# A change to a kernel

A Trainium2 kernel in raw Bass. Each change is traced through the code before it is run; then its result is given, and at the end why.

## The inputs

From the reference program:

~~~python
kernel_name = 'mk_dlrm_tower_d1_rec_r8_8b2009'
~~~

The reference program's inputs, by name, type and shape:

~~~text
dense_ctx: float32 [2048, 16]
ids: int32 [2048, 39]
tbl_0: float32 [12500, 64]
tbl_1: float32 [1000, 64]
tbl_2: float32 [1000, 64]
tbl_3: float32 [125000, 64]
tbl_4: float32 [12500, 64]
tbl_5: float32 [125000, 64]
tbl_6: float32 [1250, 64]
tbl_7: float32 [1000, 64]
tbl_8: float32 [1000, 64]
tbl_9: float32 [1000, 64]
tbl_10: float32 [125000, 64]
tbl_11: float32 [1250, 64]
tbl_12: float32 [1250, 64]
tbl_13: float32 [1250, 64]
tbl_14: float32 [1000, 64]
tbl_15: float32 [1000, 64]
tbl_16: float32 [1000, 64]
tbl_17: float32 [1250, 64]
tbl_18: float32 [1250, 64]
tbl_19: float32 [12500, 64]
tbl_20: float32 [1250, 64]
tbl_21: float32 [1250, 64]
tbl_22: float32 [1000, 64]
tbl_23: float32 [1000, 64]
tbl_24: float32 [1250, 64]
tbl_25: float32 [1250, 64]
tbl_26: float32 [1000, 64]
tbl_27: float32 [12500, 64]
tbl_28: float32 [1250, 64]
tbl_29: float32 [1000, 64]
tbl_30: float32 [1250, 64]
tbl_31: float32 [12500, 64]
tbl_32: float32 [12500, 64]
tbl_33: float32 [1250, 64]
tbl_34: float32 [1250, 64]
tbl_35: float32 [12500, 64]
tbl_36: float32 [1000, 64]
tbl_37: float32 [1000, 64]
tbl_38: float32 [1250, 64]
W_top1: float32 [144, 512]
b_top1: float32 [512]
W_top2: float32 [512, 256]
b_top2: float32 [256]
W_top3: float32 [256, 1]
L0_rec_inner_w: float32 [128, 39]
~~~

## The kernel

This version passes the check below.

~~~python
from contextlib import ExitStack
import concourse.bass as bass
from concourse import mybir
F32 = mybir.dt.float32
BF16 = mybir.dt.bfloat16
FP16 = mybir.dt.float16
I32 = mybir.dt.int32
ALU = mybir.AluOpType
ACT = mybir.ActivationFunctionType
AX = mybir.AxisListType
P = 128
PARTS = 3
BANK = 512
CHUNK_E = 8
QUARTERS = 4
ROWS = 125
SELECTED = 14
AHEAD = 10
MADE_AHEAD = 2
HIGH_AT, LOW_AT = 1, 2
LAYER1_AT, LAYER2_AT, LAYER3_AT = 2, 4, 6
def field_order(vocab):
    by_size = sorted(range(len(vocab)), key=lambda f: (vocab[f], f))
    return by_size[:SELECTED] + sorted(by_size[SELECTED:])
def at_least(engine, sem, value):
    if not (isinstance(value, int) and value <= 0):
        engine.wait_ge(sem, value)
def dlrm_tower(nc, ids, ids_by_field, tables, w_inner, dense, w1z, w1d, b1, w2, b2, w3, out):
    B, F = ids.shape
    E = tables[0].shape[1]
    U = w_inner.shape[1]
    KD = dense.shape[0]
    H1 = w1z.shape[1]
    H2 = w2.shape[1]
    M1, M2 = H1 // P, H2 // P
    TILES = B // P
    PAIRS = TILES // 2
    PB = 2 * P
    K = PARTS * F
    CHUNKS = E // CHUNK_E
    CCOLS = CHUNK_E * P
    CQ = CHUNKS // QUARTERS
    EQ = E // QUARTERS
    NS = SELECTED
    NG = F - NS
    GROUPS = NS // 2
    blocks = [tables[j].shape[0] // ROWS for j in range(NS)]
    C = blocks[0]
    assert U == P and K <= P and B % PB == 0 and M1 * PB == 2 * BANK and M2 * PB == BANK
    assert all(tables[j].shape[0] % ROWS == 0 and tables[j].shape[0] <= 2048 for j in range(NS))
    assert all(c == C for c in blocks) and GROUPS == CHUNKS - 1
    with ExitStack() as ctx:
        def sb(name, shape, dt):
            return ctx.enter_context(nc.sbuf_tensor(name, shape, dt))
        def sem(name):
            return ctx.enter_context(nc.semaphore(name))
        def sems(name, n=2):
            return [sem(f"{name}{k}") for k in range(n)]
        scratch = nc.dram_tensor("ids_fp16", [TILES, NS, P], FP16, kind="Internal").ap()
        idx = sb("idx", [P, 2, F], I32)
        emb = sb("emb", [P, 2, NG, E], F32)
        split = sb("split", [P, 2, E, P], BF16)
        moved = sb("moved", [P, 2, E, P], BF16)
        squares = sb("squares", [U, 2, EQ + 1, P], F32)
        table_parts = sb("table_parts", [ROWS, NS, C, PARTS, E], BF16)
        ids_all = sb("ids_all", [P, 2, NS, P], FP16)
        row_int = sb("row_int", [ROWS, C], I32)
        row_of = sb("row_of", [ROWS, C, P], FP16)
        onehot = sb("onehot", [ROWS, 4, 2, C, P], BF16)
        z = sb("z", [U, PB], F32)
        w_rep = sb("w_rep", [K, U], F32)
        w_parts = sb("w_parts", [K, PARTS, U], BF16)
        w1z_sb = sb("w1z_sb", [U, H1], F32)
        w1d_sb = sb("w1d_sb", [KD, H1], F32)
        w2_sb = sb("w2_sb", [P, M1, H2], F32)
        w3_sb = sb("w3_sb", [P, M2], F32)
        b1_sb = sb("b1_sb", [P, M1], F32)
        b2_sb = sb("b2_sb", [P, M2], F32)
        dense_sb = sb("dense_sb", [KD, B], F32)
        h1 = sb("h1", [P, M1, PB], F32)
        h2 = sb("h2", [P, M2, PB], F32)
        y_sb = sb("y_sb", [1, B], F32)
        stage = moved[0:ROWS, :, :, :].rearrange("p k e b -> p (k e b)").bitcast(F32)[:, 0:NS * C * E].rearrange(
            "p (j c e) -> p j c e", j=NS, c=C)
        ids_int = split[0:NS, 0, :, :].rearrange("p e b -> p (e b)").bitcast(I32)[:, 0:B]
        ids_half = split[0:NS, 1, :, :].rearrange("p e b -> p (e b)").bitcast(FP16)[:, 0:B]
        delta = ctx.enter_context(nc.psum_tensor("delta", [P, 2, CCOLS], F32))
        chosen = ctx.enter_context(nc.psum_tensor("chosen", [P, 2, BANK], F32))
        hid = ctx.enter_context(nc.psum_tensor("hid", [P, 2 * BANK], F32))
        hid2 = hid[:, 0:BANK]
        yps = hid[:, BANK:2 * BANK]
        ids_ready = sems("ids_ready")
        ids_int_ready = sem("ids_int_ready")
        ids_half_ready = sem("ids_half_ready")
        ids_scratched = sem("ids_scratched")
        ids_all_ready = sems("ids_all_ready")
        gathered = sems("gathered")
        transposed = sems("transposed")
        rows_counted = sem("rows_counted")
        row_of_ready = sem("row_of_ready")
        table_loaded = sems("table_loaded", GROUPS)
        table_high = sem("table_high")
        table_rest = sem("table_rest")
        table_mid = sem("table_mid")
        table_low = sem("table_low")
        onehot_ready = sem("onehot_ready")
        chosen_ready = sem("chosen_ready")
        chosen_placed = sem("chosen_placed")
        pad_zero = sem("pad_zero")
        w_loaded = sem("w_loaded")
        mlp_loaded = sem("mlp_loaded")
        w_step = sem("w_step")
        high_ready = sem("high_ready")
        rest_ready = sem("rest_ready")
        mid_ready = sem("mid_ready")
        low_ready = sem("low_ready")
        delta_ready = sem("delta_ready")
        squared = sem("squared")
        reduced = sem("reduced")
        hid1_ready = sem("hid1_ready")
        h1_ready = sem("h1_ready")
        hid2_ready = sem("hid2_ready")
        h2_ready = sem("h2_ready")
        y_ready = sem("y_ready")
        y_free = sem("y_free")
        stored = sem("stored")
        gather_gate = sem("gather_gate")
        sync_gate = sem("sync_gate")
        MLP_LOADS = 7
        MAIN = ROWS - ROWS % 16
        block = ctx.enter_context(nc.Block())
        def tile_after(q, k, n):
            return q + (k + n) // 2, (k + n) % 2
        def turn_ahead(q, k, c, n, last):
            d, g = (c + n) // CHUNKS, (c + n) % CHUNKS
            if g == GROUPS or (last and k + d > 1):
                return None
            return (*tile_after(q, k, d), g)
        @block.sync
        def _(sp):
            def load_ids(q, k):
                sp.dma_start(idx[:, k, :], ids[bass.ds(q * PB + k * P, P), :]).then_inc(ids_ready[k], 16)
            def load_ids_all(q, k):
                src = scratch[bass.ds(q * 2 + k, 1), :, :].rearrange("t j b -> (t j b)")
                sp.dma_start(ids_all[:, k, :, :].rearrange("p j b -> p (j b)"),
                             src.partition_broadcast(P)).then_inc(ids_all_ready[k], 16)
            def transpose_tile(q, k):
                sp.wait_ge(low_ready, 2 * q + k + 1)
                sp.sem_inc(sync_gate, 1)
                sp.wait_ge(chosen_placed, (2 * q + k + 1) * GROUPS)
                sp.sem_inc(sync_gate, 1)
                at_least(sp, delta_ready, (2 * q + k - 1) * CHUNKS)
                sp.sem_inc(sync_gate, 1)
                sp.dma_start_transpose(moved[:, k, :, :], split[:, k, :, :].rearrange("b e r -> b (e r)")
                                       ).then_inc(transposed[k], 16)
            def refill(q, k):
                sp.wait_ge(gathered[k], (q + 1) * (16 * NG))
                sp.sem_inc(sync_gate, 1)
                sp.wait_ge(onehot_ready, (2 * q + k + 1) * GROUPS)
                sp.sem_inc(sync_gate, 1)
                load_ids(q + 1, k)
                load_ids_all(q + 1, k)
            def step(q):
                for k in range(2):
                    transpose_tile(q, k)
                    refill(q, k)
            load_ids(0, 0)
            sp.dma_start(ids_int, ids_by_field[0:NS, :]).then_inc(ids_int_ready, 16)
            sp.wait_ge(ids_half_ready, 1)
            sp.dma_start(scratch.rearrange("t j b -> j t b"), ids_half.rearrange("j (t b) -> j t b", b=P)
                         ).then_inc(ids_scratched, 16)
            sp.wait_ge(ids_scratched, 16)
            for k in range(2):
                load_ids_all(0, k)
            load_ids(0, 1)
            for n in range(PARTS):
                sp.dma_start(w_rep[n * F:(n + 1) * F, :], w_inner).then_inc(w_loaded, 16)
            for dst, src in ((w1z_sb[:], w1z), (w1d_sb[:], w1d), (w2_sb[:], w2.rearrange("(k p) n -> p k n", p=P)),
                             (w3_sb[:], w3), (b1_sb[:], b1), (b2_sb[:], b2), (dense_sb[:], dense)):
                sp.dma_start(dst, src).then_inc(mlp_loaded, 16)
            sp.wait_ge(pad_zero, 1)
            step(0)
            with sp.Fori(1, PAIRS - 1) as q:
                step(q)
            for k in range(2):
                transpose_tile(PAIRS - 1, k)
            sp.wait_ge(y_free, PAIRS + 1)
            sp.dma_start(out.rearrange("b n -> n b"), y_sb[:]).then_inc(stored, 16)
            sp.wait_ge(stored, 16)
        @block.gpsimd
        def _(pool):
            def gather_pair(q):
                for k in range(2):
                    pool.wait_ge(ids_ready[k], q * 16 + 16)
                    at_least(pool, low_ready, 2 * q + k - 1)
                    pool.sem_inc(gather_gate, 1)
                    for f in range(NG):
                        nc.gpsimd.indirect_dma_start(
                            emb[:, k, f, :], None, tables[NS + f][:],
                            bass.IndirectOffsetOnAxis(ap=idx[:, k, NS + f:NS + f + 1], axis=0)
                        ).then_inc(gathered[k], 16)
            nc.gpsimd.iota(row_int[:], [[1, C]], base=0, channel_multiplier=C).then_inc(rows_counted, 1)
            gather_pair(0)
            with pool.Fori(1, PAIRS) as q:
                gather_pair(q)
        def gathered_part(k, part):
            at = part * F + NS
            return split[:, k, :, at:at + NG].rearrange("b e f -> b f e")
        @block.scalar
        def _(act):
            def split_high(q, k):
                act.wait_ge(gathered[k], q * (16 * NG) + 16 * NG)
                at_least(act, transposed[k], q * 16)
                nc.scalar.copy(gathered_part(k, 0), emb[:, k, :, :]).then_inc(high_ready, 1)
            def split_mid(q, k):
                act.wait_ge(rest_ready, 2 * q + k + 1)
                nc.scalar.copy(gathered_part(k, 1), emb[:, k, :, :]).then_inc(mid_ready, 1)
            def place_chosen(q, k, g):
                act.wait_ge(chosen_ready, (2 * q + k) * GROUPS + g + 1)
                if g == 0:
                    at_least(act, transposed[k], q * 16)
                dst = split[:, k, :, 0:K].rearrange("b e (n f) -> b f n e", n=PARTS)
                nc.scalar.copy(dst[:, 2 * g:2 * g + 2, :, :],
                               chosen[:, (k + g) % 2, 0:2 * PARTS * E].rearrange("b (j n e) -> b j n e", j=2, n=PARTS)
                               ).then_inc(chosen_placed, 1)
            def square(q, k, c):
                n = (2 * q + k) * CHUNKS + c
                act.wait_ge(delta_ready, n + 1)
                slot = c // CQ % 2
                if c % CQ == 0:
                    at_least(act, reduced, (2 * q + k) * QUARTERS + c // CQ - 1)
                e0 = c % CQ * CHUNK_E
                nc.scalar.activation(squares[:, slot, e0:e0 + CHUNK_E, :].rearrange("u e b -> u (e b)"),
                                     delta[:, c % 2, :], ACT.Square).then_inc(squared, 1)
            def relu1(q):
                act.wait_ge(hid1_ready, q + 1)
                for m in range(M1):
                    nc.scalar.activation(h1[:, m, :], hid[:, m * PB:(m + 1) * PB], ACT.Relu,
                                         bias=b1_sb[:, m:m + 1]).then_inc(h1_ready, 1)
            def relu2(q):
                act.wait_ge(hid2_ready, q + 1)
                for m in range(M2):
                    nc.scalar.activation(h2[:, m, :], hid2[:, m * PB:(m + 1) * PB], ACT.Relu,
                                         bias=b2_sb[:, m:m + 1]).then_inc(h2_ready, 1)
            def copy_y(q):
                act.wait_ge(y_ready, q + 1)
                nc.scalar.copy(y_sb[:, bass.ds(q * PB, PB)], yps[0:1, 0:PB]).then_inc(y_free, 1)
            mlp = {LAYER1_AT: relu1, LAYER2_AT: relu2, LAYER3_AT: copy_y}
            def step(q, first=False, last=False):
                for k in range(2):
                    ahead = not (last and k == 1)
                    for c in range(CHUNKS):
                        if turn := turn_ahead(q, k, c, AHEAD, last):
                            place_chosen(*turn)
                        if not first and k == 0 and c in mlp:
                            mlp[c](q - 1)
                        square(q, k, c)
                        if ahead and c == HIGH_AT:
                            split_high(*tile_after(q, k, 1))
                        if ahead and c == LOW_AT:
                            split_mid(*tile_after(q, k, 1))
            for j in range(NS):
                for rows in (slice(0, MAIN), slice(MAIN, ROWS)):
                    act.dma_start(stage[rows, j, :, :], tables[j].rearrange("(p c) e -> p c e", p=ROWS)[rows, :, :]
                                  ).then_inc(table_loaded[j // 2], 16)
            for g in range(GROUPS + 2):
                if g < GROUPS:
                    act.wait_ge(table_loaded[g], 4 * 16)
                    for j in (2 * g, 2 * g + 1):
                        last = nc.scalar.copy(table_parts[:, j, :, 0, :], stage[:, j, :, :])
                    last.then_inc(table_high, 1)
                if 0 < g <= GROUPS:
                    act.wait_ge(table_rest, g)
                    for j in (2 * g - 2, 2 * g - 1):
                        last = nc.scalar.copy(table_parts[:, j, :, 1, :], stage[:, j, :, :])
                    last.then_inc(table_mid, 1)
                if g == 2:
                    act.wait_ge(pad_zero, 1)
                if g >= 2:
                    place_chosen(0, 0, g - 2)
            split_high(0, 0)
            split_mid(0, 0)
            for n in range(CHUNKS, AHEAD):
                place_chosen(0, 1, n - CHUNKS)
            act.wait_ge(mlp_loaded, 16 * MLP_LOADS)
            act.sem_inc(y_free, 1)
            step(0, first=True)
            with act.Fori(1, PAIRS - 1) as q:
                step(q)
            step(PAIRS - 1, last=True)
            relu1(PAIRS - 1)
            relu2(PAIRS - 1)
            copy_y(PAIRS - 1)
        @block.vector
        def _(dve):
            def split_rest(q, k):
                dve.wait_ge(high_ready, 2 * q + k + 1)
                nc.vector.tensor_tensor(emb[:, k, :, :], emb[:, k, :, :], gathered_part(k, 0),
                                        ALU.subtract).then_inc(rest_ready, 1)
            def split_low(q, k):
                dve.wait_ge(mid_ready, 2 * q + k + 1)
                nc.vector.tensor_tensor(gathered_part(k, 2), emb[:, k, :, :], gathered_part(k, 1),
                                        ALU.subtract).then_inc(low_ready, 1)
            def make_onehot(q, k, g):
                n = (2 * q + k) * GROUPS + g
                if g == 0:
                    dve.wait_ge(ids_all_ready[k], q * 16 + 16)
                at_least(dve, chosen_ready, n - 2)
                for j in (2 * g, 2 * g + 1):
                    last = nc.vector.tensor_tensor(
                        onehot[:, g % 4, j % 2, :, :],
                        ids_all[0:ROWS, k, j, :].unsqueeze(1).to_broadcast([ROWS, C, P]), row_of[:], ALU.is_equal)
                last.then_inc(onehot_ready, 1)
            def reduce_quarter(q, k, r, first=False):
                n = (2 * q + k) * QUARTERS + r
                dve.wait_ge(squared, (2 * q + k) * CHUNKS + (r + 1) * CQ)
                at_least(dve, reduced, n)
                if r == QUARTERS - 1:
                    if not first and k == 0:
                        dve.wait_ge(hid1_ready, q)
                    dst = z[:, k * P:(k + 1) * P]
                else:
                    dst = squares[:, (r + 1) % 2, EQ, :]
                nc.vector.tensor_reduce(dst, squares[:, r % 2, 0:EQ + (r > 0), :].rearrange("u e b -> u b e"),
                                        AX.X, ALU.add).then_inc(reduced, 1)
            def step(q, first=False, last=False):
                for k in range(2):
                    ahead = not (last and k == 1)
                    for c in range(CHUNKS):
                        if turn := turn_ahead(q, k, c, AHEAD + MADE_AHEAD, last):
                            make_onehot(*turn)
                        if ahead and c == HIGH_AT:
                            split_rest(*tile_after(q, k, 1))
                        if ahead and c == LOW_AT:
                            split_low(*tile_after(q, k, 1))
                        if c % CQ == CQ - 1:
                            reduce_quarter(q, k, c // CQ, first)
            dve.wait_ge(ids_int_ready, 16)
            nc.vector.tensor_copy(ids_half, ids_int).then_inc(ids_half_ready, 1)
            dve.wait_ge(rows_counted, 1)
            nc.vector.tensor_copy(row_of[:], row_int[:].unsqueeze(2).to_broadcast([ROWS, C, P])
                                  ).then_inc(row_of_ready, 1)
            dve.wait_ge(row_of_ready, 1)
            dve.wait_ge(ids_scratched, 16)
            nc.vector.memset(split[:, :, :, K:P], 0.0).then_inc(pad_zero, 1)
            for g in range(GROUPS + 1):
                if g < GROUPS:
                    dve.wait_ge(table_high, g + 1)
                    for j in (2 * g, 2 * g + 1):
                        last = nc.vector.tensor_tensor(stage[:, j, :, :], stage[:, j, :, :],
                                                       table_parts[:, j, :, 0, :], ALU.subtract)
                    last.then_inc(table_rest, 1)
                if g > 0:
                    dve.wait_ge(table_mid, g)
                    for j in (2 * g - 2, 2 * g - 1):
                        last = nc.vector.tensor_tensor(table_parts[:, j, :, 2, :], stage[:, j, :, :],
                                                       table_parts[:, j, :, 1, :], ALU.subtract)
                    last.then_inc(table_low, 1)
                    make_onehot(0, 0, g - 1)
            dve.wait_ge(w_loaded, 16 * PARTS)
            done = 0
            for n in range(PARTS):
                nc.vector.tensor_copy(w_parts[:, n, :], w_rep[:]).then_inc(w_step, 1)
                done += 1
                if n < PARTS - 1:
                    dve.wait_ge(w_step, done)
                    nc.vector.tensor_tensor(w_rep[:], w_rep[:], w_parts[:, n, :], ALU.subtract).then_inc(w_step, 1)
                    done += 1
                    dve.wait_ge(w_step, done)
            split_rest(0, 0)
            split_low(0, 0)
            for n in range(CHUNKS, AHEAD + MADE_AHEAD):
                make_onehot(0, 1, n - CHUNKS)
            step(0, first=True)
            with dve.Fori(1, PAIRS - 1) as q:
                step(q)
            step(PAIRS - 1, last=True)
        @block.tensor
        def _(pe):
            def choose(q, k, g):
                n = (2 * q + k) * GROUPS + g
                pe.wait_ge(onehot_ready, n + 1)
                at_least(pe, chosen_placed, n - 1)
                for j in (2 * g, 2 * g + 1):
                    at = j % 2 * PARTS * E
                    for c in range(C):
                        last = nc.tensor.matmul(chosen[:, (k + g) % 2, at:at + PARTS * E], onehot[:, g % 4, j % 2, c, :],
                                                table_parts[:, j, c, :, :].rearrange("p n e -> p (n e)"),
                                                start=(c == 0), stop=(c == C - 1))
                last.then_inc(chosen_ready, 1)
            def product(q, k, c):
                n = (2 * q + k) * CHUNKS + c
                at_least(pe, squared, n - 1)
                for part in range(PARTS):
                    for h in range(CCOLS // BANK):
                        e0 = c * CHUNK_E + h * (BANK // P)
                        last = nc.tensor.matmul(delta[:, c % 2, h * BANK:(h + 1) * BANK], w_parts[:, part, :],
                                                moved[0:K, k, e0:e0 + BANK // P, :].rearrange("r e b -> r (e b)"),
                                                start=(part == 0), stop=(part == PARTS - 1))
                last.then_inc(delta_ready, 1)
            def layer1(q):
                pe.wait_ge(reduced, (q + 1) * (2 * QUARTERS))
                pe.wait_ge(y_free, q + 1)
                for m in range(M1):
                    o = hid[:, m * PB:(m + 1) * PB]
                    nc.tensor.matmul(o, w1z_sb[:, m * P:(m + 1) * P], z[:], start=True, stop=False)
                    last = nc.tensor.matmul(o, w1d_sb[:, m * P:(m + 1) * P], dense_sb[:, bass.ds(q * PB, PB)],
                                            start=False, stop=True)
                last.then_inc(hid1_ready, 1)
            def layer2(q):
                pe.wait_ge(h1_ready, q * M1 + M1)
                for m in range(M2):
                    for j in range(M1):
                        last = nc.tensor.matmul(hid2[:, m * PB:(m + 1) * PB], w2_sb[:, j, m * P:(m + 1) * P],
                                                h1[:, j, :], start=(j == 0), stop=(j == M1 - 1))
                last.then_inc(hid2_ready, 1)
            def layer3(q):
                pe.wait_ge(h2_ready, q * M2 + M2)
                for j in range(M2):
                    last = nc.tensor.matmul(yps[0:1, 0:PB], w3_sb[:, j:j + 1], h2[:, j, :],
                                            start=(j == 0), stop=(j == M2 - 1))
                last.then_inc(y_ready, 1)
            mlp = {LAYER1_AT: layer1, LAYER2_AT: layer2, LAYER3_AT: layer3}
            def step(q, first=False, last=False):
                for k in range(2):
                    for c in range(CHUNKS):
                        if turn := turn_ahead(q, k, c, AHEAD, last):
                            choose(*turn)
                        if not first and k == 0 and c in mlp:
                            mlp[c](q - 1)
                        if c == 0:
                            pe.wait_ge(transposed[k], q * 16 + 16)
                        product(q, k, c)
            for g in range(GROUPS):
                pe.wait_ge(table_low, g + 1)
                choose(0, 0, g)
            for n in range(CHUNKS, AHEAD):
                choose(0, 1, n - CHUNKS)
            pe.wait_ge(w_step, 2 * PARTS - 1)
            pe.wait_ge(mlp_loaded, 16 * MLP_LOADS)
            step(0, first=True)
            with pe.Fori(1, PAIRS - 1) as q:
                step(q)
            step(PAIRS - 1, last=True)
            layer1(PAIRS - 1)
            layer2(PAIRS - 1)
            layer3(PAIRS - 1)
def kernel(**inputs):
    import numpy as np
    import concourse.bacc as bacc
    from concourse.bass_utils import run_bass_kernel_spmd
    nc = bacc.Bacc("TRN2", target_bir_lowering=False, num_devices=1)
    arrays = {}
    def dram(name, a):
        arrays[name] = np.ascontiguousarray(a)
        return nc.dram_tensor(name, a.shape, mybir.dt.from_np(a.dtype), kind="ExternalInput").ap()
    fields = inputs["ids"].shape[1]
    order = field_order([inputs[f"tbl_{f}"].shape[0] for f in range(fields)])
    z_units = inputs["L0_rec_inner_w"].shape[0]
    ids = dram("ids", inputs["ids"][:, order])
    ids_by_field = dram("ids_by_field", inputs["ids"][:, order].T)
    tables = [dram(f"tbl_{f}", inputs[f"tbl_{f}"]) for f in order]
    w_inner = dram("w_inner", inputs["L0_rec_inner_w"][:, order].T)
    dense = dram("dense", inputs["dense_ctx"].T)
    w1z = dram("w1z", inputs["W_top1"][:z_units])
    w1d = dram("w1d", inputs["W_top1"][z_units:])
    b1 = dram("b1", inputs["b_top1"].reshape(-1, P).T)
    w2 = dram("w2", inputs["W_top2"])
    b2 = dram("b2", inputs["b_top2"].reshape(-1, P).T)
    w3 = dram("w3", inputs["W_top3"].reshape(-1, P).T)
    out = nc.dram_tensor("out", (inputs["ids"].shape[0], 1), F32, kind="ExternalOutput").ap()
    dlrm_tower(nc, ids, ids_by_field, tables, w_inner, dense, w1z, w1d, b1, w2, b2, w3, out)
    r = run_bass_kernel_spmd(nc, [arrays], core_ids=[0])
    return r.results[0]["out"]
~~~

## The check

Each version is built for the chip and then run in the instruction-level simulator with its race detector on. The run must end, and the outputs must be finite and agree with the reference within bounds. A version can fail by a data race, a semaphore race, a deadlock, NaN or inf, wrong values, a read of memory that it has not written, or a refusal by the build. The simulator fills memory that was never written with NaN and refuses most reads of bytes that still belong to an earlier tile.

## Change 1, to the kernel above

~~~diff
--- before.py
+++ after.py
@@ -15,7 +15,7 @@
 QUARTERS = 4
 ROWS = 125
 SELECTED = 14
-AHEAD = 10
+AHEAD = 15
 MADE_AHEAD = 2
 HIGH_AT, LOW_AT = 1, 2
 LAYER1_AT, LAYER2_AT, LAYER3_AT = 2, 4, 6
@@ -25,7 +25,7 @@
 def at_least(engine, sem, value):
     if not (isinstance(value, int) and value <= 0):
         engine.wait_ge(sem, value)
-def dlrm_tower(nc, ids, ids_by_field, tables, w_inner, dense, w1z, w1d, b1, w2, b2, w3, out):
+def dlrm_tower(nc, ids, ids_by_field, selected, tables, w_inner, dense, w1z, w1d, b1, w2, b2, w3, out):
     B, F = ids.shape
     E = tables[0].shape[1]
     U = w_inner.shape[1]
@@ -44,11 +44,16 @@
     NS = SELECTED
     NG = F - NS
     GROUPS = NS // 2
-    blocks = [tables[j].shape[0] // ROWS for j in range(NS)]
-    C = blocks[0]
+    group_tables = [t[j:j + 2] for t in selected for j in range(0, t.shape[0], 2)]
+    blocks = [t.shape[1] // ROWS for t in group_tables]
+    block_at = [2 * sum(blocks[:g]) for g in range(GROUPS + 1)]
+    kinds = sorted(set(blocks))
+    CMAX = max(blocks)
+    MADE_SLOTS = 4
+    BEFORE = MADE_SLOTS - (GROUPS % MADE_SLOTS > 0)
     assert U == P and K <= P and B % PB == 0 and M1 * PB == 2 * BANK and M2 * PB == BANK
-    assert all(tables[j].shape[0] % ROWS == 0 and tables[j].shape[0] <= 2048 for j in range(NS))
-    assert all(c == C for c in blocks) and GROUPS == CHUNKS - 1
+    assert all(t.shape[0] == 2 and t.shape[1] % ROWS == 0 and t.shape[1] <= 2048 for t in group_tables)
+    assert len(group_tables) == GROUPS and CHUNKS - 1 <= GROUPS <= CHUNKS
     with ExitStack() as ctx:
         def sb(name, shape, dt):
             return ctx.enter_context(nc.sbuf_tensor(name, shape, dt))
@@ -62,11 +67,11 @@
         split = sb("split", [P, 2, E, P], BF16)
         moved = sb("moved", [P, 2, E, P], BF16)
         squares = sb("squares", [U, 2, EQ + 1, P], F32)
-        table_parts = sb("table_parts", [ROWS, NS, C, PARTS, E], BF16)
+        table_parts = sb("table_parts", [ROWS, block_at[GROUPS], PARTS, E], BF16)
         ids_all = sb("ids_all", [P, 2, NS, P], FP16)
-        row_int = sb("row_int", [ROWS, C], I32)
-        row_of = sb("row_of", [ROWS, C, P], FP16)
-        onehot = sb("onehot", [ROWS, 4, 2, C, P], BF16)
+        row_int = sb("row_int", [ROWS, len(kinds), CMAX], I32)
+        row_of = sb("row_of", [ROWS, len(kinds), CMAX, P], FP16)
+        onehot = sb("onehot", [ROWS, MADE_SLOTS, 2, CMAX, P], BF16)
         z = sb("z", [U, PB], F32)
         w_rep = sb("w_rep", [K, U], F32)
         w_parts = sb("w_parts", [K, PARTS, U], BF16)
@@ -80,8 +85,14 @@
         h1 = sb("h1", [P, M1, PB], F32)
         h2 = sb("h2", [P, M2, PB], F32)
         y_sb = sb("y_sb", [1, B], F32)
-        stage = moved[0:ROWS, :, :, :].rearrange("p k e b -> p (k e b)").bitcast(F32)[:, 0:NS * C * E].rearrange(
-            "p (j c e) -> p j c e", j=NS, c=C)
+        stage_a = moved[0:ROWS, :, :, :].rearrange("p k e b -> p (k e b)").bitcast(F32).rearrange(
+            "p (n e) -> p n e", e=E)
+        stage_b = squares[0:ROWS, :, :, :].rearrange("p k e b -> p (k e b)").rearrange("p (n e) -> p n e", e=E)
+        in_a = sum(block_at[g + 1] <= 2 * P // 2 for g in range(GROUPS))
+        def stage(g, n=1):
+            if g < in_a:
+                return stage_a[:, block_at[g]:block_at[g + n], :]
+            return stage_b[:, block_at[g] - block_at[in_a]:block_at[g + n] - block_at[in_a], :]
         ids_int = split[0:NS, 0, :, :].rearrange("p e b -> p (e b)").bitcast(I32)[:, 0:B]
         ids_half = split[0:NS, 1, :, :].rearrange("p e b -> p (e b)").bitcast(FP16)[:, 0:B]
         delta = ctx.enter_context(nc.psum_tensor("delta", [P, 2, CCOLS], F32))
@@ -127,13 +138,26 @@
         gather_gate = sem("gather_gate")
         sync_gate = sem("sync_gate")
         MLP_LOADS = 7
+        cuts = {0, 1, 2, 4, in_a, GROUPS} | {sum(t.shape[0] // 2 for t in selected[:n]) for n in range(len(selected))}
+        cuts = sorted(cuts)
+        load_sets = [(a, b - a) for a, b in zip(cuts, cuts[1:])]
+        set_starts = [a for a, _ in load_sets]
         MAIN = ROWS - ROWS % 16
+        def set_tables(g, n):
+            for t in selected:
+                if g < t.shape[0] // 2:
+                    return t[2 * g:2 * (g + n)]
+                g -= t.shape[0] // 2
         block = ctx.enter_context(nc.Block())
         def tile_after(q, k, n):
             return q + (k + n) // 2, (k + n) % 2
+        def mlp_run(q, k):
+            return (q, 0, PB) if k is None else (q + k, k * P, P)
+        def bank_of(k, g):
+            return (k * GROUPS + g) % 2
         def turn_ahead(q, k, c, n, last):
             d, g = (c + n) // CHUNKS, (c + n) % CHUNKS
-            if g == GROUPS or (last and k + d > 1):
+            if g >= GROUPS or (last and k + d > 1):
                 return None
             return (*tile_after(q, k, d), g)
         @block.sync
@@ -184,7 +208,7 @@
                 step(q)
             for k in range(2):
                 transpose_tile(PAIRS - 1, k)
-            sp.wait_ge(y_free, PAIRS + 1)
+            sp.wait_ge(y_free, PAIRS + 2)
             sp.dma_start(out.rearrange("b n -> n b"), y_sb[:]).then_inc(stored, 16)
             sp.wait_ge(stored, 16)
         @block.gpsimd
@@ -196,10 +220,11 @@
                     pool.sem_inc(gather_gate, 1)
                     for f in range(NG):
                         nc.gpsimd.indirect_dma_start(
-                            emb[:, k, f, :], None, tables[NS + f][:],
+                            emb[:, k, f, :], None, tables[f][:],
                             bass.IndirectOffsetOnAxis(ap=idx[:, k, NS + f:NS + f + 1], axis=0)
                         ).then_inc(gathered[k], 16)
-            nc.gpsimd.iota(row_int[:], [[1, C]], base=0, channel_multiplier=C).then_inc(rows_counted, 1)
+            for n, c in enumerate(kinds):
+                nc.gpsimd.iota(row_int[:, n, 0:c], [[1, c]], base=0, channel_multiplier=c).then_inc(rows_counted, 1)
             gather_pair(0)
             with pool.Fori(1, PAIRS) as q:
                 gather_pair(q)
@@ -221,7 +246,7 @@
                     at_least(act, transposed[k], q * 16)
                 dst = split[:, k, :, 0:K].rearrange("b e (n f) -> b f n e", n=PARTS)
                 nc.scalar.copy(dst[:, 2 * g:2 * g + 2, :, :],
-                               chosen[:, (k + g) % 2, 0:2 * PARTS * E].rearrange("b (j n e) -> b j n e", j=2, n=PARTS)
+                               chosen[:, bank_of(k, g), 0:2 * PARTS * E].rearrange("b (j n e) -> b j n e", j=2, n=PARTS)
                                ).then_inc(chosen_placed, 1)
             def square(q, k, c):
                 n = (2 * q + k) * CHUNKS + c
@@ -232,19 +257,22 @@
                 e0 = c % CQ * CHUNK_E
                 nc.scalar.activation(squares[:, slot, e0:e0 + CHUNK_E, :].rearrange("u e b -> u (e b)"),
                                      delta[:, c % 2, :], ACT.Square).then_inc(squared, 1)
-            def relu1(q):
-                act.wait_ge(hid1_ready, q + 1)
+            def relu1(q, k=None):
+                r, _, w = mlp_run(q, k)
+                act.wait_ge(hid1_ready, r + 1)
                 for m in range(M1):
-                    nc.scalar.activation(h1[:, m, :], hid[:, m * PB:(m + 1) * PB], ACT.Relu,
+                    nc.scalar.activation(h1[:, m, 0:w], hid[:, m * PB:m * PB + w], ACT.Relu,
                                          bias=b1_sb[:, m:m + 1]).then_inc(h1_ready, 1)
-            def relu2(q):
-                act.wait_ge(hid2_ready, q + 1)
+            def relu2(q, k=None):
+                r, _, w = mlp_run(q, k)
+                act.wait_ge(hid2_ready, r + 1)
                 for m in range(M2):
-                    nc.scalar.activation(h2[:, m, :], hid2[:, m * PB:(m + 1) * PB], ACT.Relu,
+                    nc.scalar.activation(h2[:, m, 0:w], hid2[:, m * PB:m * PB + w], ACT.Relu,
                                          bias=b2_sb[:, m:m + 1]).then_inc(h2_ready, 1)
-            def copy_y(q):
-                act.wait_ge(y_ready, q + 1)
-                nc.scalar.copy(y_sb[:, bass.ds(q * PB, PB)], yps[0:1, 0:PB]).then_inc(y_free, 1)
+            def copy_y(q, k=None):
+                r, at, w = mlp_run(q, k)
+                act.wait_ge(y_ready, r + 1)
+                nc.scalar.copy(y_sb[:, bass.ds(q * PB + at, w)], yps[0:1, 0:w]).then_inc(y_free, 1)
             mlp = {LAYER1_AT: relu1, LAYER2_AT: relu2, LAYER3_AT: copy_y}
             def step(q, first=False, last=False):
                 for k in range(2):
@@ -254,26 +282,27 @@
                             place_chosen(*turn)
                         if not first and k == 0 and c in mlp:
                             mlp[c](q - 1)
+                        if last and k == 1 and c in mlp:
+                            mlp[c](q, 0)
                         square(q, k, c)
                         if ahead and c == HIGH_AT:
                             split_high(*tile_after(q, k, 1))
                         if ahead and c == LOW_AT:
                             split_mid(*tile_after(q, k, 1))
-            for j in range(NS):
+            for g, n in load_sets:
                 for rows in (slice(0, MAIN), slice(MAIN, ROWS)):
-                    act.dma_start(stage[rows, j, :, :], tables[j].rearrange("(p c) e -> p c e", p=ROWS)[rows, :, :]
-                                  ).then_inc(table_loaded[j // 2], 16)
+                    act.dma_start(stage(g, n)[rows].rearrange("p (j c) e -> p j (c e)", j=2 * n),
+                                  set_tables(g, n).rearrange("j (p c) e -> p j (c e)", p=ROWS)[rows]
+                                  ).then_inc(table_loaded[g], 16)
             for g in range(GROUPS + 2):
                 if g < GROUPS:
-                    act.wait_ge(table_loaded[g], 4 * 16)
-                    for j in (2 * g, 2 * g + 1):
-                        last = nc.scalar.copy(table_parts[:, j, :, 0, :], stage[:, j, :, :])
-                    last.then_inc(table_high, 1)
+                    if g in set_starts:
+                        act.wait_ge(table_loaded[g], 2 * 16)
+                    nc.scalar.copy(table_parts[:, block_at[g]:block_at[g + 1], 0, :], stage(g)).then_inc(table_high, 1)
                 if 0 < g <= GROUPS:
                     act.wait_ge(table_rest, g)
-                    for j in (2 * g - 2, 2 * g - 1):
-                        last = nc.scalar.copy(table_parts[:, j, :, 1, :], stage[:, j, :, :])
-                    last.then_inc(table_mid, 1)
+                    nc.scalar.copy(table_parts[:, block_at[g - 1]:block_at[g], 1, :], stage(g - 1)
+                                   ).then_inc(table_mid, 1)
                 if g == 2:
                     act.wait_ge(pad_zero, 1)
                 if g >= 2:
@@ -281,16 +310,17 @@
             split_high(0, 0)
             split_mid(0, 0)
             for n in range(CHUNKS, AHEAD):
-                place_chosen(0, 1, n - CHUNKS)
+                if turn := turn_ahead(0, 0, 0, n, False):
+                    place_chosen(*turn)
             act.wait_ge(mlp_loaded, 16 * MLP_LOADS)
             act.sem_inc(y_free, 1)
             step(0, first=True)
             with act.Fori(1, PAIRS - 1) as q:
                 step(q)
             step(PAIRS - 1, last=True)
-            relu1(PAIRS - 1)
-            relu2(PAIRS - 1)
-            copy_y(PAIRS - 1)
+            relu1(PAIRS - 1, 1)
+            relu2(PAIRS - 1, 1)
+            copy_y(PAIRS - 1, 1)
         @block.vector
         def _(dve):
             def split_rest(q, k):
@@ -305,11 +335,13 @@
                 n = (2 * q + k) * GROUPS + g
                 if g == 0:
                     dve.wait_ge(ids_all_ready[k], q * 16 + 16)
-                at_least(dve, chosen_ready, n - 2)
-                for j in (2 * g, 2 * g + 1):
+                at_least(dve, chosen_ready, n + 1 - BEFORE)
+                c = blocks[g]
+                for j in range(2):
                     last = nc.vector.tensor_tensor(
-                        onehot[:, g % 4, j % 2, :, :],
-                        ids_all[0:ROWS, k, j, :].unsqueeze(1).to_broadcast([ROWS, C, P]), row_of[:], ALU.is_equal)
+                        onehot[:, g % MADE_SLOTS, j, 0:c, :],
+                        ids_all[0:ROWS, k, 2 * g + j, :].unsqueeze(1).to_broadcast([ROWS, c, P]),
+                        row_of[:, kinds.index(c), 0:c, :], ALU.is_equal)
                 last.then_inc(onehot_ready, 1)
             def reduce_quarter(q, k, r, first=False):
                 n = (2 * q + k) * QUARTERS + r
@@ -337,25 +369,24 @@
                             reduce_quarter(q, k, c // CQ, first)
             dve.wait_ge(ids_int_ready, 16)
             nc.vector.tensor_copy(ids_half, ids_int).then_inc(ids_half_ready, 1)
-            dve.wait_ge(rows_counted, 1)
-            nc.vector.tensor_copy(row_of[:], row_int[:].unsqueeze(2).to_broadcast([ROWS, C, P])
-                                  ).then_inc(row_of_ready, 1)
-            dve.wait_ge(row_of_ready, 1)
-            dve.wait_ge(ids_scratched, 16)
-            nc.vector.memset(split[:, :, :, K:P], 0.0).then_inc(pad_zero, 1)
+            dve.wait_ge(rows_counted, len(kinds))
+            for n, c in enumerate(kinds):
+                nc.vector.tensor_copy(row_of[:, n, 0:c, :], row_int[:, n, 0:c].unsqueeze(2).to_broadcast([ROWS, c, P])
+                                      ).then_inc(row_of_ready, 1)
+            dve.wait_ge(row_of_ready, len(kinds))
             for g in range(GROUPS + 1):
                 if g < GROUPS:
                     dve.wait_ge(table_high, g + 1)
-                    for j in (2 * g, 2 * g + 1):
-                        last = nc.vector.tensor_tensor(stage[:, j, :, :], stage[:, j, :, :],
-                                                       table_parts[:, j, :, 0, :], ALU.subtract)
-                    last.then_inc(table_rest, 1)
+                    nc.vector.tensor_tensor(stage(g), stage(g), table_parts[:, block_at[g]:block_at[g + 1], 0, :],
+                                            ALU.subtract).then_inc(table_rest, 1)
+                if g == 1:
+                    dve.wait_ge(ids_scratched, 16)
+                    nc.vector.memset(split[:, :, :, K:P], 0.0).then_inc(pad_zero, 1)
                 if g > 0:
                     dve.wait_ge(table_mid, g)
-                    for j in (2 * g - 2, 2 * g - 1):
-                        last = nc.vector.tensor_tensor(table_parts[:, j, :, 2, :], stage[:, j, :, :],
-                                                       table_parts[:, j, :, 1, :], ALU.subtract)
-                    last.then_inc(table_low, 1)
+                    before = slice(block_at[g - 1], block_at[g])
+                    nc.vector.tensor_tensor(table_parts[:, before, 2, :], stage(g - 1), table_parts[:, before, 1, :],
+                                            ALU.subtract).then_inc(table_low, 1)
                     make_onehot(0, 0, g - 1)
             dve.wait_ge(w_loaded, 16 * PARTS)
             done = 0
@@ -370,7 +401,8 @@
             split_rest(0, 0)
             split_low(0, 0)
             for n in range(CHUNKS, AHEAD + MADE_AHEAD):
-                make_onehot(0, 1, n - CHUNKS)
+                if turn := turn_ahead(0, 0, 0, n, False):
+                    make_onehot(*turn)
             step(0, first=True)
             with dve.Fori(1, PAIRS - 1) as q:
                 step(q)
@@ -381,12 +413,14 @@
                 n = (2 * q + k) * GROUPS + g
                 pe.wait_ge(onehot_ready, n + 1)
                 at_least(pe, chosen_placed, n - 1)
-                for j in (2 * g, 2 * g + 1):
-                    at = j % 2 * PARTS * E
-                    for c in range(C):
-                        last = nc.tensor.matmul(chosen[:, (k + g) % 2, at:at + PARTS * E], onehot[:, g % 4, j % 2, c, :],
-                                                table_parts[:, j, c, :, :].rearrange("p n e -> p (n e)"),
-                                                start=(c == 0), stop=(c == C - 1))
+                for j in range(2):
+                    at = j * PARTS * E
+                    for c in range(blocks[g]):
+                        last = nc.tensor.matmul(chosen[:, bank_of(k, g), at:at + PARTS * E],
+                                                onehot[:, g % MADE_SLOTS, j, c, :],
+                                                table_parts[:, block_at[g] + j * blocks[g] + c, :, :].rearrange(
+                                                    "p n e -> p (n e)"),
+                                                start=(c == 0), stop=(c == blocks[g] - 1))
                 last.then_inc(chosen_ready, 1)
             def product(q, k, c):
                 n = (2 * q + k) * CHUNKS + c
@@ -398,26 +432,29 @@
                                                 moved[0:K, k, e0:e0 + BANK // P, :].rearrange("r e b -> r (e b)"),
                                                 start=(part == 0), stop=(part == PARTS - 1))
                 last.then_inc(delta_ready, 1)
-            def layer1(q):
-                pe.wait_ge(reduced, (q + 1) * (2 * QUARTERS))
-                pe.wait_ge(y_free, q + 1)
+            def layer1(q, k=None):
+                r, at, w = mlp_run(q, k)
+                pe.wait_ge(reduced, (2 * q + 1 + (k is None or k)) * QUARTERS)
+                pe.wait_ge(y_free, r + 1)
                 for m in range(M1):
-                    o = hid[:, m * PB:(m + 1) * PB]
-                    nc.tensor.matmul(o, w1z_sb[:, m * P:(m + 1) * P], z[:], start=True, stop=False)
-                    last = nc.tensor.matmul(o, w1d_sb[:, m * P:(m + 1) * P], dense_sb[:, bass.ds(q * PB, PB)],
+                    o = hid[:, m * PB:m * PB + w]
+                    nc.tensor.matmul(o, w1z_sb[:, m * P:(m + 1) * P], z[:, at:at + w], start=True, stop=False)
+                    last = nc.tensor.matmul(o, w1d_sb[:, m * P:(m + 1) * P], dense_sb[:, bass.ds(q * PB + at, w)],
                                             start=False, stop=True)
                 last.then_inc(hid1_ready, 1)
-            def layer2(q):
-                pe.wait_ge(h1_ready, q * M1 + M1)
+            def layer2(q, k=None):
+                r, _, w = mlp_run(q, k)
+                pe.wait_ge(h1_ready, r * M1 + M1)
                 for m in range(M2):
                     for j in range(M1):
-                        last = nc.tensor.matmul(hid2[:, m * PB:(m + 1) * PB], w2_sb[:, j, m * P:(m + 1) * P],
-                                                h1[:, j, :], start=(j == 0), stop=(j == M1 - 1))
+                        last = nc.tensor.matmul(hid2[:, m * PB:m * PB + w], w2_sb[:, j, m * P:(m + 1) * P],
+                                                h1[:, j, 0:w], start=(j == 0), stop=(j == M1 - 1))
                 last.then_inc(hid2_ready, 1)
-            def layer3(q):
-                pe.wait_ge(h2_ready, q * M2 + M2)
+            def layer3(q, k=None):
+                r, _, w = mlp_run(q, k)
+                pe.wait_ge(h2_ready, r * M2 + M2)
                 for j in range(M2):
-                    last = nc.tensor.matmul(yps[0:1, 0:PB], w3_sb[:, j:j + 1], h2[:, j, :],
+                    last = nc.tensor.matmul(yps[0:1, 0:w], w3_sb[:, j:j + 1], h2[:, j, 0:w],
                                             start=(j == 0), stop=(j == M2 - 1))
                 last.then_inc(y_ready, 1)
             mlp = {LAYER1_AT: layer1, LAYER2_AT: layer2, LAYER3_AT: layer3}
@@ -428,6 +465,8 @@
                             choose(*turn)
                         if not first and k == 0 and c in mlp:
                             mlp[c](q - 1)
+                        if last and k == 1 and c in mlp:
+                            mlp[c](q, 0)
                         if c == 0:
                             pe.wait_ge(transposed[k], q * 16 + 16)
                         product(q, k, c)
@@ -435,16 +474,17 @@
                 pe.wait_ge(table_low, g + 1)
                 choose(0, 0, g)
             for n in range(CHUNKS, AHEAD):
-                choose(0, 1, n - CHUNKS)
+                if turn := turn_ahead(0, 0, 0, n, False):
+                    choose(*turn)
             pe.wait_ge(w_step, 2 * PARTS - 1)
             pe.wait_ge(mlp_loaded, 16 * MLP_LOADS)
             step(0, first=True)
             with pe.Fori(1, PAIRS - 1) as q:
                 step(q)
             step(PAIRS - 1, last=True)
-            layer1(PAIRS - 1)
-            layer2(PAIRS - 1)
-            layer3(PAIRS - 1)
+            layer1(PAIRS - 1, 1)
+            layer2(PAIRS - 1, 1)
+            layer3(PAIRS - 1, 1)
 def kernel(**inputs):
     import numpy as np
     import concourse.bacc as bacc
@@ -459,7 +499,10 @@
     z_units = inputs["L0_rec_inner_w"].shape[0]
     ids = dram("ids", inputs["ids"][:, order])
     ids_by_field = dram("ids_by_field", inputs["ids"][:, order].T)
-    tables = [dram(f"tbl_{f}", inputs[f"tbl_{f}"]) for f in order]
+    sizes = sorted({inputs[f"tbl_{f}"].shape[0] for f in order[:SELECTED]})
+    selected = [dram(f"selected_{v}", np.stack([inputs[f"tbl_{f}"] for f in order[:SELECTED]
+                                                if inputs[f"tbl_{f}"].shape[0] == v])) for v in sizes]
+    tables = [dram(f"tbl_{f}", inputs[f"tbl_{f}"]) for f in order[SELECTED:]]
     w_inner = dram("w_inner", inputs["L0_rec_inner_w"][:, order].T)
     dense = dram("dense", inputs["dense_ctx"].T)
     w1z = dram("w1z", inputs["W_top1"][:z_units])
@@ -469,6 +512,6 @@
     b2 = dram("b2", inputs["b_top2"].reshape(-1, P).T)
     w3 = dram("w3", inputs["W_top3"].reshape(-1, P).T)
     out = nc.dram_tensor("out", (inputs["ids"].shape[0], 1), F32, kind="ExternalOutput").ap()
-    dlrm_tower(nc, ids, ids_by_field, tables, w_inner, dense, w1z, w1d, b1, w2, b2, w3, out)
+    dlrm_tower(nc, ids, ids_by_field, selected, tables, w_inner, dense, w1z, w1d, b1, w2, b2, w3, out)
     r = run_bass_kernel_spmd(nc, [arrays], core_ids=[0])
     return r.results[0]["out"]
~~~

### Trace

1. Hunks in order.
- `AHEAD` goes 10 to 15; `MADE_AHEAD` stays 2, so DVE looks 17 turns ahead.
- `dlrm_tower` takes `selected`; `blocks` is redefined; `group_tables`, `block_at`, `kinds`, `CMAX`, `MADE_SLOTS`, `BEFORE` are new.
- `table_parts`, `row_int`, `row_of`, `onehot` are reshaped; `stage` becomes a function over `moved` and `squares`.
- `cuts`, `load_sets`, `set_tables`, `mlp_run`, `bank_of` are new; the `turn_ahead` test becomes `g >= GROUPS`.
- SP: the final `y_free` wait rises to `PAIRS + 2`.
- Pool: gathers from `tables[f]`; one iota per kind.
- ACT: bank from `bank_of`; MLP stages take a half-pair; table loads and splits go by group; the prologue uses `turn_ahead`.
- DVE: `make_onehot` wait and operands; one `row_of` per kind; pad memset moved to g == 1; prologue uses `turn_ahead`.
- PE: `choose` indexing, MLP halves, prologue.
- Host: the selected tables are stacked by size.

2. Shapes. `GROUPS` = 7, and the old assert gave `CHUNKS` = 8, E = 64, CQ = 2. All 14 selected tables share one C, hence one vocabulary of 125·C rows, so `selected` holds one array of 14 tables and `kinds = [C]`. The old `stage` took 896·C of the 8192 floats of `moved`, so C ≤ 9. `block_at[7]` = 14·C ≤ 126 ≤ 128, so `in_a` = 7 and the `squares` stage is unused. Reshaped buffers keep their sizes. Nothing fails here.

3. Table loads. `cuts` = {0, 1, 2, 4, 7}, giving sets (0,1), (1,1), (2,2), (4,3). Each set issues two DMAs on its own `table_loaded[g]`, and `act.wait_ge(table_loaded[g], 2 * 16)` waits for their whole sum; the Trainium skill (DMA page) says only the full count means landed, and here no third DMA shares the semaphore. Groups 3, 5 and 6 follow a wait already taken for their set. The source `"j (p c) e -> p j (c e)"` puts row p·C + c at partition p, as the iota does with `channel_multiplier=c`. Consistent.

4. Does the moved memset meet the id views in `split`? It still follows `dve.wait_ge(ids_scratched, 16)`, and ACT waits `pad_zero` at g == 2 before `place_chosen(0, 0, 0)`. Before that, ACT at g = 1 and g = 2 needs from DVE only `table_rest` 1 and 2, which DVE gives before the memset. No cycle, no race.

5. One-hot slots. `BEFORE` = 4 − 1 = 3, so the wait is `chosen_ready >= n - 2`, the old value. Slot of g = 0 was last used at g = 4 of the tile before, turn n − 3, complete at count n − 2. Slot 3 is last used seven turns back. `bank_of` = (7k + g) % 2 equals (k + g) % 2. Both close.

6. ACT and PE with AHEAD 15. At c = 0, 15 gives d = 1, g = 7: None. At c = 1..7, d = 2 and g = 0..6, so step (q, k) chooses and places tile (q + 1, k). Is `split[:, k]` free? `place_chosen` at g == 0 waits `transposed[k]` for (q + 1)·16, the transpose of (q, k), already required by that step's products. In the last step k + 2 > 1 gives None. In step PAIRS − 2 the targets are (PAIRS − 1, 0) and (PAIRS − 1, 1), both real. Closed for these engines.

7. DVE looks ahead by 17. c = 0 gives 17: d = 2, g = 1. c = 5 gives 22: d = 2, g = 6. c = 6 gives 23: g = 7, None. c = 7 gives 24: d = 3, g = 0. So DVE starts g = 0 of the tile three ahead: (q + 1, 1) from k = 0 and (q + 2, 0) from k = 1.

8. First trips. The prologue range(8, 17) makes (0, 1, 0..6), then n = 16 makes (1, 0, 0). That waits `ids_all_ready[0]` ≥ 32, posted by `refill(0, 0)`. That refill follows `transpose_tile(0, 0)`, which needs `low_ready` 1 (`split_low(0, 0)` came earlier on DVE) and `chosen_placed` 7; the refill also needs `onehot_ready` 7, already met. `chosen_ready` ≥ 12 comes from PE's prologue, which chooses all 14 turns. DVE proceeds.

9. Middle trip. At (q, 1), c = 7, `make_onehot(q + 2, 0, 0)` waits `ids_all_ready[0]` ≥ (q + 3)·16, from `refill(q + 1, 0)`. Its transpose needs `low_ready` 2q + 3 (`split_low` at (q, 1), c = 2), `chosen_placed` (2q + 3)·7 (placed during (q, 0)) and `delta_ready` (2q + 1)·8. All precede; no cycle while q + 1 ≤ PAIRS − 2.

10. Last non-last step: q = PAIRS − 2, the last trip of `dve.Fori(1, PAIRS - 1)`. At k = 1, c = 7, is the target guarded? The guard is `g >= GROUPS or (last and k + d > 1)`; g = 0 and `last` is False, so it returns (PAIRS, 0, 0), a tile past the end. `make_onehot` then runs `dve.wait_ge(ids_all_ready[k], q * 16 + 16)` with q = PAIRS, k = 0: it needs 16·PAIRS + 16.

11. Who increments `ids_all_ready[0]`? `load_ids_all(0, 0)` once, and `refill(q, 0)` for q = 0 and the SP loop's 1..PAIRS − 2: PAIRS − 1 times. The total is 16·PAIRS. SP's final part issues `transpose_tile` and the store of `out`, no refill. The wait is 16 short on every schedule. With the old 12, c = 7 gave 19: d = 2, so the third tile ahead never arose.

12. What stops behind it? `make_onehot` precedes `reduce_quarter` at c = 7, so the last quarter of tile (PAIRS − 2, 1) is never reduced. PE's `layer1(PAIRS - 2)` in the last step waits `reduced` ≥ 8·(PAIRS − 1) and sits there; ACT waits on `hid1_ready`, and SP waits for `y_free`. No queue can release DVE.

13. Remaining places. `y_free`: 1 + (PAIRS − 1) + 2 = PAIRS + 2, matching SP. The half runs use r = PAIRS − 1 and PAIRS, and `layer1(q, 0)` waits 4·(2q + 1) reductions, which cover `z[:, 0:P]`. `hid` reuse is held by `y_free >= r + 1`. z's rewrite at k = 0 waits `hid1_ready`, which also covers the k = 1 half. No earlier race shows in these lines.

14. Ranking: the unsatisfiable `ids_all_ready[0]` wait at the end of step PAIRS − 2 is certain and is the only fault found; the earlier trips are ordered. Forecast: the kernel builds, runs through its main loop, and then hangs with DVE waiting for ids of a tile that is never loaded.

Verdict before the run: it deadlocks (chance of passing: 3 in 100).

### Result

The version deadlocked.

~~~text
DeadlockException: Deadlock detected!
simulate(): machine quiescent with 9 timeline(s) still parked — deadlock:
  The program has branches, so an instruction said to be still to come may never run.
  Core 0: DVE is stuck at I-2667 (FusedRegOps, just before kernel.py:341): ids_all_ready0 (Sem105) is 128 and must be >= 144. Everything found on this core that adds to it has run; SP I-138 (DMACopy, kernel.py:169) is the last in program order.
  Core 0: PE is stuck at I-2462 (EventSemaphore, just before kernel.py:441): reduced (Sem137) is 55 and must be >= 56. DVE I-1156 (TensorReduce, kernel.py:356) adds 1 on each pass of its loop, and DVE is stuck in that loop at I-2667; 15 more instructions would add to it.
  Core 0: ACT is stuck at I-886 (Activation, kernel.py:264): hid1_ready (Sem138) is 6 and must be >= 7. PE I-2470 (Matmult, kernel.py:442) would add 1, but comes 8 instructions after I-2462, where PE is stuck; 2 more instructions would add to it.
  Core 0: PL is stuck at I-2640 (EventSemaphore): barrier_Pool_Activation_PE_DVE_SP_gather (Sem96) is 0 and must be >= 4. SP I-2637 (Drain, just after kernel.py:212) would add 1, but comes 6 instructions after I-180, where SP is stuck; 3 more instructions would add to it.
  Core 0: SP is stuck at I-180 (EventSemaphore, just before
~~~

## Trying a fix

Steps 10 and 11 found this: `ids_all_ready0` at 128, needing 144, is 16·PAIRS against 16·PAIRS + 16 with PAIRS = 8; `reduced` 55 of 56 is step 12. A repair must limit DVE to two tiles ahead; `MADE_AHEAD = 1` does so and keeps `AHEAD = 15`.

~~~diff
--- before.py
+++ after.py
@@ -17,5 +17,5 @@
 SELECTED = 14
 AHEAD = 15
-MADE_AHEAD = 2
+MADE_AHEAD = 1
 HIGH_AT, LOW_AT = 1, 2
 LAYER1_AT, LAYER2_AT, LAYER3_AT = 2, 4, 6
~~~

DVE looks 16 turns ahead: c = 0..6 give d = 2, g = 0..6, and c = 7 gives g = 7, hence None. The prologue makes exactly tile (0, 1). Each one-hot still precedes PE's choice by one chunk, and the slot wait is unchanged. The last wait asks for 128, which `refill(6, 0)` supplies. The remaining risk is the final half-batch layers, never reached in the failing run; their counts and column ranges close on paper. Chance of passing: 93 in 100.

The patched version passed the check.

The run passed, which confirms the cure; the patched version was not run on a chip. The fault is removed: DVE no longer asks for a third tile ahead. The patch gives up one turn of DVE's lead over PE, two turns becoming one. The word "must" in the try is too strict: only the turn at k = 1, c = 7 of step PAIRS − 2 asks for a tile past the end, and peeling off that step with a guard against tile (PAIRS, 0) would also remove the fault (not tested). The 128 that `refill(6, 0)` supplies is for the last wait on `ids_all_ready[0]`; DVE's last such wait of all is for tile (7, 1), on `ids_all_ready[1]`, and `refill(6, 1)` supplies its 128. The bound is still implicit, and `assert AHEAD + MADE_AHEAD <= 2 * CHUNKS` beside the other assertions would hold it. That line was not tested.

## Why change 1 failed

A look-ahead may reach only tiles that some load supplies. In `turn_ahead` the `last` guard is off in every trip before the peeled step, so, with the guard, the peeling, the loads and `make_onehot` left as they are, the distance itself must stop at two tiles ahead. The original sum of 12 protected these lines.

A chip would hang too (not run): the increments do not exist, and the Trainium skill's page on debugging hangs lists unsatisfiable semaphore waits as a cause.

The trace in hindsight. The forecast was right, and steps 7, 10 and 11 decided it.

Step 12 is false in "SP waits for `y_free`". DVE stops at q = 6, k = 1, so `split_low` for tile (7, 1) never runs and `low_ready` ends at 15. SP's `transpose_tile(7, 1)` needs 16 and halts there, before the `y_free` wait; the message's SP entry is cut before its semaphore, so this rests on the code.

The hang in the last trip settles that the first and middle trips of steps 8 and 9 do proceed. The patched version's pass also bears out step 13, whose half-batch layers the failing run never reached.

To carry over. When a look-ahead distance in a software pipeline grows, work out the largest tile offset at the last chunk, and check that the step before the peeled last one, where the `last` guard is off, cannot ask for a tile that no load supplies.
